# A change to a kernel

A Trainium2 kernel in raw Bass. Each change is traced through the code before it is run; then its result is given, and at the end why.

## The inputs

The reference program's inputs, by name, type and shape:

~~~text
L0_attn_x: float32 [2, 1024, 128]
L0_attn_Wq: float32 [128, 128]
L0_attn_Wk: float32 [128, 128]
L0_attn_Wv: float32 [128, 128]
L0_attn_Wf: float32 [128, 128]
L0_attn_bf: float32 [128]
L0_attn_Wg: float32 [128, 128]
L0_attn_Wout: float32 [128, 128]
L0_attn_gamma: float32 [128]
L0_attn_beta: float32 [128]
L0_ffn_W1: float32 [512, 128]
L0_ffn_b1: float32 [512]
L0_ffn_W2: float32 [128, 512]
L0_ffn_b2: float32 [128]
L1_attn_W_attn: float32 [128, 256]
L1_attn_b_attn: float32 [256]
L1_attn_W_k2: float32 [128, 128]
L1_attn_b_k2: float32 [128]
L1_attn_W_proj: float32 [128, 128]
L1_attn_b_proj: float32 [128]
L1_ffn_Wr: float32 [8, 128]
L1_ffn_br: float32 [8]
L1_ffn_W1: float32 [8, 512, 128]
L1_ffn_b1: float32 [8, 512]
L1_ffn_W2: float32 [8, 128, 512]
L1_ffn_b2: float32 [8, 128]
L2_attn_ln_gamma: float32 [128]
L2_attn_ln_beta: float32 [128]
L2_attn_Wq: float32 [128, 1024]
L2_attn_Wk: float32 [128, 1024]
L2_attn_Wv: float32 [128, 1024]
L2_attn_Wo: float32 [1024, 128]
L2_ffn_w_up: float32 [512, 128]
L2_ffn_w_down: float32 [128, 512]
L3_attn_lmlg: float32 [128]
L3_attn_theta: float32 [128]
L3_attn_last_conv_init: float32 [128]
L3_ffn_norm_g: float32 [128]
L3_ffn_norm_b: float32 [128]
L3_ffn_slot_g: float32 [128]
L3_ffn_slot_b: float32 [128]
L3_ffn_scale: float32 [1]
L3_ffn_slot_embeds: float32 [16, 64, 128]
L3_ffn_Wg: float32 [16, 128, 256]
L3_ffn_bg: float32 [16, 256]
L3_ffn_Wu: float32 [16, 128, 256]
L3_ffn_bu: float32 [16, 256]
L3_ffn_Wd: float32 [16, 256, 128]
L3_ffn_bd: float32 [16, 128]
~~~

## The kernel

This version passes the check below. Parts that the changes do not touch are left out, as marked.

~~~python
from contextlib import ExitStack
import numpy as np
import concourse.bass as bass
from concourse import mybir
F32 = mybir.dt.float32
F32R = mybir.dt.float32r
BF16 = mybir.dt.bfloat16
ALU = mybir.AluOpType
ACT = mybir.ActivationFunctionType
AX = mybir.AxisListType.X
P = 128
D = 128
BATCH, SEQ = 2, 1024
TOK = BATCH * SEQ
NT = TOK // P
# ... lines 16 to 18 left out
TPC = CH // P
DFF = 4 * D
MFF = DFF // P
# ... lines 22 to 24 left out
ds = bass.ds
class Stage:
# ... lines 27 to 35 left out
    def sb(self, name, shape, dt=F32):
        return self.stack.enter_context(self.nc.sbuf_tensor(f"{self.name}_{name}", shape, dt))
    def ps(self, name, shape, dt=F32):
        return self.stack.enter_context(self.nc.psum_tensor(f"{self.name}_{name}", shape, dt))
    def sem(self, name):
        self.sems.append(self.nc.alloc_semaphore(name=f"{self.name}_{name}"))
        return self.sems[-1]
class Chain:
    def __init__(self, eng, sem, first=0):
        self.eng, self.sem, self.first, self.n = eng, sem, first, 0
    def step(self, ins):
        ins.then_inc(self.sem, 1)
        self.n += 1
        self.eng.wait_ge(self.sem, self.first + self.n)
# ... lines 50 to 62 left out
def wait(eng, sem, value):
    if not (isinstance(value, int) and value <= 0):
        eng.wait_ge(sem, at_turn(value))
def per_token(col, width):
    n = col.shape[1]
    return col.unsqueeze(2).to_broadcast([P, n, width])
def per_feature(row, tiles):
    return row.unsqueeze(1).to_broadcast([P, tiles, row.shape[1]])
def normalise(nc, C, name, src, dst, dstT=None, again=None, gamma=None, beta=None, columns=None, tiles=NT, fetch=None):
    HALF = tiles // 2
    with Stage(nc, name) as S:
# ... lines 74 to 79 left out
        counted, measured, spread_ok, rooted, scaled = (S.sem("counted"), S.sem("measured"), S.sem("spread_ok"),
                                                        S.sem("rooted"), S.sem("scaled"))
        own, normed, turned_ok, stored = S.sem("own"), S.sem("normed"), S.sem("turned_ok"), S.sem("stored")
# ... lines 83 to 152 left out
class NextNorm:
    def __init__(self, C, S, X, xn, xnT, banks, again=None, columns=None, by_scalar=False, tag="n"):
        self.by_scalar, self.offset = by_scalar, S.sb(tag + "_offset", [P, NCH, TPC])
        self.moved, self.powered, self.finished = S.sem(tag + "_moved"), S.sem(tag + "_powered"), S.sem(tag + "_finished")
        self.C, self.X, self.xn, self.xnT, self.banks, self.again, self.columns = C, X, xn, xnT, banks, again, columns
# ... lines 158 to 160 left out
        self.counted, self.measured, self.spread_ok = S.sem(tag + "_counted"), S.sem(tag + "_measured"), S.sem(tag + "_spread_ok")
        self.rooted, self.joined, self.scaled = S.sem(tag + "_rooted"), S.sem(tag + "_joined"), S.sem(tag + "_scaled")
        self.normed, self.turned, self.stored = S.sem(tag + "_normed"), S.sem(tag + "_turned"), S.sem(tag + "_stored")
    def count(self, dve, n):
        ins = dve.bn_stats(self.stats[:, n, :], self.X[:, n, :])
        if n % TPC == TPC - 1:
            ins.then_inc(self.counted, 1)
    def sum_up(self, dve, g):
        dve.wait_ge(self.counted, g + 1)
# ... lines 170 to 203 left out
    def join(self, dve, g):
        if self.again == "rms":
            dve.wait_ge(self.rooted, g + 1)
            dve.scalar_tensor_tensor(out=self.factor[:, g, :], in0=self.roots[:, g, 1, :], scalar=RMS_EPS,
                                     in1=self.roots[:, g, 0, :], op0=ALU.mult, op1=ALU.add).then_inc(self.joined, 1)
            dve.wait_ge(self.joined, g + 1)
# ... lines 210 to 227 left out
    def apply(self, dve, n):
        g, k = n // TPC, n % TPC
        if k == 0:
            if self.again == "rms":
                dve.wait_ge(self.rooted, g + 1)
                dve.scalar_tensor_tensor(out=self.factor[:, g, :], in0=self.roots[:, g, 1, :], scalar=RMS_EPS,
                                         in1=self.roots[:, g, 0, :], op0=ALU.mult, op1=ALU.add).then_inc(self.joined, 1)
                dve.wait_ge(self.joined, g + 1)
# ... lines 236 to 244 left out
    def turn(self, pe, g):
# ... lines 246 to 250 left out
        for k in range(TPC):
            mm = pe.transpose(self.banks[g % len(self.banks)][:, k * P:(k + 1) * P], self.xn[:, g * TPC + k, :], self.C.ident[:, :])
        mm.then_inc(self.turned, 1)
    def store(self, act, g):
        act.wait_ge(self.turned, g + 1)
        at, bank = slice(g * CH, (g + 1) * CH), self.banks[g % len(self.banks)]
        if self.columns is None:
            act.copy(self.xnT[:, at], bank).then_inc(self.stored, 1)
# ... lines 259 to 265 stand in the diff
        sign = S.sb("sign", [P, NW, DFF])
        below = S.sb("below", [P, NW, DFF])
# ... lines 268 to 280 stand in the diff
            @block.sync
            def _(sp):
                def fetch_weights(k):
                    W1, W2, floor, up, down = weights[k]
                    sp.dma_start(raw[:, 2 * k, :].rearrange("p (m d) -> p m d", m=MFF),
                                 W1.rearrange("(m p) d -> p m d", p=P)).then_inc(w_loaded, 16)
                    sp.dma_start(raw[:, 2 * k + 1, :], W2).then_inc(w_loaded, 16)
                for k in range(len(weights)):
                    fetch_weights(k)
                for b in range(BATCH):
                    sp.dma_start(X[:, b * TPB:(b + 1) * TPB, :], I["L0_attn_x"][b].rearrange("(t p) d -> p t d", p=P)
# ... lines 292 to 300 stand in the diff
                chain = Chain(pool, made)
                chain.step(pool.memset(C.ident[:, :], 0.0))
                chain.step(pool.affine_select(out=C.ident[:, :], in_=C.ident[:, :], compare_op=ALU.not_equal,
                                              fill=1.0, base=0, pattern=[[-1, P]], channel_multiplier=1))
                chain.step(pool.memset(C.ones[:, :], 1.0))
                pool.iota(steps[:, :], pattern=[[-1, DIST0 + SEQ]], base=DIST0, channel_multiplier=1).then_inc(stepped, 1)
                pool.memset(C.zeros[:, :], 0.0)
                pool.memset(C.rms_eps[:, :], RMS_EPS)
# ... lines 309 to 318 stand in the diff
                    pool.memset(E.multiples[:, t:t + 1], float(t * P))
                for t in range(NSL):
                    pool.memset(E.tiles[:, t:t + 1], float(t))
                pool.memset(E.same[:, :, :], 1.0).then_inc(tabled, 1)
                pool.memset(E.before[:, :], 1.0).then_inc(tabled, 1)
                pool.wait_ge(tabled, 2)
                pool.memset(E.same[:, :, 0:1], 0.0)
                pool.affine_select(out=E.before[:, :], in_=E.before[:, :], compare_op=ALU.is_gt, fill=0.0, base=0,
                                   pattern=[[1, P]], channel_multiplier=-1)
            @block.vector
            def _(dve):
                chain = Chain(dve, own)
                dve.wait_ge(w_loaded, 16 * NW)
                for w in range(NW):
                    dve.tensor_reduce(rows[:, w:w + 1], raw[:, w, :], AX, ALU.add,
                                      apply_absolute_value=True).then_inc(summed, 1)
# ... lines 335 to 340 left out
                for w in range(NW):
                    dve.tensor_scalar(below[:, w, :], raw[:, w, :], neg_cut[:, w:w + 1], None, ALU.is_lt).then_inc(below_ok, 1)
# ... lines 343 to 350 left out
            def _(act):
                act.wait_ge(stepped, 1)
                act.copy(signed_steps[:, :], steps[:, :]).then_inc(signed, 1)
# ... lines 354 to 359 left out
            def _(pe):
                pe.wait_ge(made, 3)
                pe.wait_ge(summed, NW)
                pe.matmul(total[:, 0:NW], C.ones[:, :], rows[:, :], start=True, stop=True).then_inc(totalled, 1)
# ... lines 364 to 368 left out
def ffn(nc, C, name, X, xn, xnT, up, down, b1, b2, fetch=None):
    with Stage(nc, name) as S:
# ... lines 371 to 374 left out
        p_up = S.ps("p_up", [P, MFF, CH])
# ... lines 376 to 384 left out
        with nc.Block() as block:
# ... lines 386 to 448 left out
            def _(dve):
                def add(c):
                    tiles = slice(c * TPC, (c + 1) * TPC)
# ... lines 452 to 482 left out
def ffn_rms(nc, C, name, X, xn, xnT, up, down, fetch=None, make_aside=None, again=None, columns=None):
    G = NT // TPC
    with Stage(nc, name) as S:
# ... lines 486 to 490 left out
        p_up = [S.ps(f"p_up{k}", [P, CH]) for k in range(2)]
        p_turn = [S.ps(f"p_turn{k}", [P, CH]) for k in range(2)]
        p_out = [S.ps(f"p_out{k}", [P, CH]) for k in range(2)]
        x_high, x_low = S.sem("x_high"), S.sem("x_low")
        up_ready, gelu_done, squared = S.sem("up_ready"), S.sem("gelu_done"), S.sem("squared")
        turn_ready, copied, down_done, added = S.sem("turn_ready"), S.sem("copied"), S.sem("down_done"), S.sem("added")
# ... lines 497 to 621 left out
H, HD = 16, 8
# ... lines 623 to 638 left out
def scan_over_tokens(nc, C, S, G, E, W, bf, xnT, mixed):
# ... lines 640 to 652 left out
    p_out = S.ps("p_out", [P, SEQ])
# ... lines 654 to 656 left out
    scanned, summed, out_stored = S.sem("scanned"), S.sem("summed"), S.sem("out_stored")
# ... lines 658 to 666 left out
    with nc.Block() as block:
        @block.tensor
        def _(pe):
# ... lines 670 to 680 left out
            def raw(entry):
# ... lines 682 to 745 left out
        def _(dve):
# ... lines 747 to 756 left out
            for s in range(STEPS_OF):
# ... lines 758 to 768 left out
                wait(dve, summed, s - 1)
# ... lines 770 to 772 left out
def gate_and_project(nc, C, X, xn, xnT, mixed, Wg, Wout):
    G = NT // TPC
    with Stage(nc, "gate") as S:
# ... lines 776 to 785 left out
        with nc.Block() as block:
# ... lines 787 to 830 left out
            def _(dve):
# ... lines 832 to 853 left out
                gated(G - 1)
                for g in range(2, G):
                    add(g)
# ... lines 857 to 863 stand in the diff
        self.W2T = S.sb("W2T", [P, NEXP, MFF, D])
        self.b1 = S.sb("b1", [P, NEXP * MFF])
        self.b2 = S.sb("b2", [P, NEXP * D])
        self.WrT = S.sb("WrT", [P, NEXP])
        self.br = S.sb("br", [P, NEXP])
        self.rank = S.sb("rank", [P, NEXP])
        self.before = S.sb("before", [P, P])
# ... lines 871 to 879 stand in the diff
        sp.dma_start(raw1[:, two, :, :].rearrange("p e m d -> p (e m) d"),
                     I["L1_ffn_W1"][two].rearrange("e (m p) d -> p (e m) d", p=P)).then_inc(E.fetched, 16)
        sp.dma_start(raw2[:, two, :], I["L1_ffn_W2"][two].rearrange("e d f -> d e f")).then_inc(E.fetched, 16)
    sp.dma_start(E.b1[:, :], I["L1_ffn_b1"].rearrange("e (m p) -> p (e m)", p=P), allow_slow_non_contiguous=True
                 ).then_inc(E.fetched, 16)
    sp.dma_start(E.b2[:, :], I["L1_ffn_b2"].rearrange("e d -> (e d)").partition_broadcast(P)).then_inc(E.fetched, 16)
    sp.dma_start(E.WrT[:, :], I["L1_ffn_Wr"].rearrange("e d -> d e"), allow_slow_non_contiguous=True).then_inc(E.fetched, 16)
    sp.dma_start(E.br[:, :], I["L1_ffn_br"].partition_broadcast(P)).then_inc(E.fetched, 16)
TWO_PI = (6.28125, 0.0019350051879882812, 3.0199159819567e-07)
ROUND = 1.5 * 2.0 ** 23
class ResonatorNumbers:
    def __init__(self, C, S):
        self.C = C
        self.gamma, self.turns, self.angle = (S.sb(f"r_{n}", [P, 1]) for n in ("gamma", "turns", "angle"))
        self.cosine = S.sb("r_cosine", [P, 1])
        self.own, self.own_act, self.decayed, self.reduced, self.cos_done = (
            S.sem(f"r_{n}") for n in ("own", "own_act", "decayed", "reduced", "cos_done"))
    def scalar(self, act):
        chain, gamma = Chain(act, self.own_act), self.gamma
# ... lines 899 to 902 left out
    def reduce_angle(self, dve):
        chain, turns, angle, theta = Chain(dve, self.own), self.turns, self.angle, self.C.res_columns[:, 1:2]
# ... lines 905 to 913 left out
        dve.tensor_scalar(angle[:, :], angle[:, :], -1.0, float(np.pi / 2), ALU.mult, ALU.add).then_inc(self.reduced, 1)
        self.steps = chain.n
    def join(self, dve):
        chain, gamma, last = Chain(dve, self.own, self.steps), self.gamma, self.C.res_columns[:, 2:3]
# ... lines 918 to 923 left out
        chain.step(dve.tensor_tensor(gamma[:, :], gamma[:, :], gamma[:, :], ALU.mult))
        chain.step(dve.scalar_tensor_tensor(out=past1, in0=past1, scalar=2.0, in1=gamma[:, :], op0=ALU.mult, op1=ALU.subtract))
        chain.step(dve.tensor_tensor(past1, past1, last, ALU.mult))
# ... lines 927 to 936 stand in the diff
        first = S.sb("first", [P, NT])
        pick = S.sb("pick", [P, NEXP, NT])
        upto = S.sb("upto", [P, NEXP, NT])
# ... lines 940 to 942 left out
        used = S.sb("used", [P, NEXP])
        ends = S.sb("ends", [P, NEXP])
        begins = S.sb("begins", [P, NEXP])
# ... lines 946 to 960 stand in the diff
        p_weights = S.ps("p_weights", [P, 2, DFF])
        p_out = S.ps("p_out", [P, 2, CH])
        numbers = ResonatorNumbers(C, S) if raw is None else None
# ... lines 964 to 1016 stand in the diff
                    wait(pe, whole_done, j - 1)
                    wait(pe, w1_ready, j + 1)
                    for m in range(MFF):
                        mm = pe.matmul(p_up[j % 2][:, m * P:(m + 1) * P], w1[j % 2][:, m * P:(m + 1) * P],
                                       xT[:, j * P:(j + 1) * P], start=True, stop=True)
                    mm.then_inc(up_ready, 1)
                def turn_weights(e):
                    p = p_out if e % 2 else p_weights
                    wait(pe, first_stored, e - 1)
                    wait(pe, second_stored, e - 1)
                    for w in range(2):
                        for m in range(MFF):
                            block_of = raw[0][:, e, m, :] if w == 0 else raw[1][:, e, m * P:(m + 1) * P]
                            mm = pe.transpose(p[:, w, m * P:(m + 1) * P], block_of, C.ident[:, :])
                    mm.then_inc(weights_turned, 1)
                def down(j):
# ... lines 1033 to 1039 left out
                pe.wait_ge(E.fetched, 16 * (NEXP + 4))
                for t in range(NT):
                    mm = pe.matmul(p_x[0][:, t * NEXP:(t + 1) * NEXP], xnT[:, t * P:(t + 1) * P], E.WrT[:, :],
                                   start=True, stop=True)
                mm.then_inc(logits_ready, 1)
                pe.wait_ge(summed, 1)
                pe.matmul(p_up[1][:, 0:NEXP], C.ones[:, :], upto[:, :, NT - 1], start=True, stop=True).then_inc(totals, 1)
                pe.wait_ge(summed, 2)
                pe.matmul(p_up[0][:, 0:P], E.before[:, :], pick[:, :, :].rearrange("p e t -> p (e t)"), start=True, stop=False)
# ... lines 1049 to 1055 stand in the diff
                pe.wait_ge(owned, 1)
# ... lines 1057 to 1068 stand in the diff
                for g in range(NT // TPC):
                    norm.turn(pe, g)
            @block.scalar
            def _(act):
                def store_x(g):
# ... lines 1074 to 1082 stand in the diff
                    for e in range(NEXP):
                        act.wait_ge(weights_turned, e + 1)
                        act.copy(E.W1T[:, e, :], (p_out if e % 2 else p_weights)[:, 0, :]).then_inc(first_stored, 1)
                act.wait_ge(owned, 1)
                owners = [act.value_load(owner_index[0:1, j:j + 1], min_val=0, max_val=NEXP - 1) for j in range(NSL)]
                def bring_w1(j):
                    wait(act, first_stored, NEXP if raw is not None else 0)
                    wait(act, up_ready, j - 1)
                    act.copy(w1[j % 2][:, :], E.W1T[:, ds(owners[j], 1), :].rearrange("p e f -> p (e f)")).then_inc(w1_ready, 1)
# ... lines 1092 to 1106 stand in the diff
                    if g:
                        norm.store(act, g - 1)
                norm.store(act, NT // TPC - 1)
            @block.vector
            def _(dve):
                chain = Chain(dve, own)
                dve.wait_ge(logits_ready, 1)
                chain.step(dve.tensor_tensor(logits[:, :, :], p_x[0][:, 0:NT * NEXP].rearrange("p (t e) -> p t e", e=NEXP),
                                             per_feature(E.br[:, :], NT), ALU.add))
                chain.step(dve.tensor_reduce(best[:, :], logits[:, :, :], AX, ALU.max))
                chain.step(dve.tensor_tensor(tied[:, :, :], logits[:, :, :], per_token(best[:, :], NEXP), ALU.is_equal))
                chain.step(dve.tensor_tensor(tied[:, :, :], tied[:, :, :], per_feature(E.rank[:, :], NT), ALU.mult))
                chain.step(dve.tensor_reduce(first[:, :], tied[:, :, :], AX, ALU.max))
                chain.step(dve.tensor_tensor(pick[:, :, :].rearrange("p e t -> p t e"), tied[:, :, :],
                                             per_token(first[:, :], NEXP), ALU.is_equal))
                dve.tensor_tensor_scan(upto[:, :, :].rearrange("p e t -> p (e t)"), E.same[:, :, :].rearrange("p e t -> p (e t)"),
                                       pick[:, :, :].rearrange("p e t -> p (e t)"), 0.0, ALU.mult, ALU.add).then_inc(summed, 1)
                dve.wait_ge(summed, 1)
                dve.tensor_tensor(earlier[:, :, :], upto[:, :, :], pick[:, :, :], ALU.subtract).then_inc(summed, 1)
                dve.wait_ge(totals, 1)
                chain.step(dve.tensor_copy(count[:, :], p_up[1][:, 0:NEXP]))
                chain.step(dve.tensor_tensor(more[:, :, :], count[:, :].unsqueeze(2).to_broadcast([P, NEXP, NT]),
                                             E.multiples[:, :].unsqueeze(1).to_broadcast([P, NEXP, NT]), ALU.is_gt))
# ... lines 1130 to 1146 stand in the diff
                    numbers.join(dve)
                if raw is not None:
                    for e in range(NEXP):
# ... lines 1150 to 1157 stand in the diff
                                      p_up[j % 2][:, :].rearrange("p (m t) -> p m t", t=P),
                                      E.b1[:, ds(owners[j] * MFF, MFF)].unsqueeze(2).to_broadcast([P, MFF, P]), ALU.add
# ... lines 1160 to 1167 stand in the diff
                    if j + 1 < NSL:
                        add_bias(j + 1)
                    if j:
                        finish(j - 1)
                finish(NSL - 1)
# ... lines 1173 to 1187 left out
KR = len(PAIRS) * HD
NM = 2
KM = KR + NM
QH = 4
# ... lines 1192 to 1213 left out
def stacked_attention_mixer(nc, C, I, X, xn, xnT):
    with Stage(nc, "mix1") as M:
        parts = {n: nc.dram_tensor(f"mix1_{n}", [NP, HD, UNITS, SEQ], BF16, kind="Internal") for n in ("q", "k", "k2")}
# ... lines 1217 to 1219 left out
        Y = [both[:, n, :, :] for n in range(2)]
# ... lines 1221 to 1231 left out
def send_parts(sp, parts, splits, name, n, b, sent):
    for a in range(NP):
        sp.dma_start(parts[name][a, :, b * H:(b + 1) * H, :].rearrange("d h s -> h d s"),
                     splits[n][:, a * TOK + b * SEQ:a * TOK + (b + 1) * SEQ]).then_inc(sent, 16)
def project_and_split(nc, C, I, xn, xnT, parts, V, splits, late_sent, sets, out_bias, shifted, masks, halves, ident16):
    PAIR = float(np.array([0x3F803F80], np.uint32).view(np.float32)[0])
    SCALE = float(HD) ** -0.5
    with Stage(nc, "mix1_proj") as S:
# ... lines 1240 to 1248 left out
        loaded, biased, shifted_ok, cleared = S.sem("loaded"), S.sem("biased"), S.sem("shifted_ok"), S.sem("cleared")
        ready, stored, split = S.sem("ready"), S.sem("stored"), S.sem("split")
        own, rest_ready = S.sem("own"), S.sem("rest_ready")
        sent, masked, ones_set = S.sem("sent"), S.sem("masked"), S.sem("ones_set")
        with nc.Block() as block:
            @block.sync
            def _(sp):
# ... lines 1256 to 1259 left out
                sp.dma_start(bias[:, 2:3], I["L1_attn_b_k2"].unsqueeze(1)).then_inc(loaded, 16)
# ... lines 1261 to 1269 left out
                sp.wait_ge(sent, 16 * NP * 2)
# ... lines 1271 to 1275 left out
                sp.wait_ge(sent, 16 * NP * 3)
# ... lines 1277 to 1314 left out
            def _(pool):
# ... lines 1316 to 1322 left out
                for i in range(2):
                    rows = slice(i * 64, (i + 1) * 64)
                    for half in range(2):
                        pool.affine_select(out=halves[rows, half, :], in_=halves[rows, half, :], compare_op=ALU.not_equal,
                                           fill=1.0, base=64 * half, pattern=[[-1, P]], channel_multiplier=1)
                        for form in range(3):
                            pool.affine_select(out=masks[rows, form, half, :], in_=masks[rows, form, half, :],
                                               compare_op=ALU.is_ge, fill=-BIG, base=64 * half - min(form, 1),
                                               pattern=[[-1, P]], channel_multiplier=1).then_inc(masked, 1)
# ... lines 1332 to 1353 left out
def causal_attention(nc, C, X, parts, splits, late_sent, k2_sent, sets, out_bias, V, Y, shifted, masks, halves, ident16):
# ... lines 1355 to 1364 left out
    SLOT = {entry: k for k, entry in enumerate(x for x in ORDER if x[0] in "STY")}
    with Stage(nc, "mix1_a") as S:
# ... lines 1367 to 1384 left out
        with nc.Block() as block:
# ... lines 1386 to 1410 left out
            def _(pool):
                def mask(m, n):
# ... lines 1413 to 1415 left out
                    ins = pool.affine_select(out=e[:, buf, :, 0:P], in_=e[:, buf, :, 0:P], compare_op=ALU.is_ge, fill=0.0,
                                             base=-strict, pattern=[[0, QH], [1, P]], channel_multiplier=-1)
# ... lines 1418 to 1422 left out
                def errors(m):
                    b, h0 = m * QH // H, m * QH % H
                    tiles, cols = slice(b * TPB, (b + 1) * TPB), slice(h0 * HD, (h0 + QH) * HD)
# ... lines 1426 to 1439 left out
            def _(pe):
# ... lines 1441 to 1443 left out
                def scores(m, s):
# ... lines 1445 to 1447 left out
                    slot = free_slot(("S", s, m))
                    n, w = m % SETS, min((g + 1) * P - c * CH, CH)
                    form = 0 if m < QUADS else 2 if g else 1
                    for j in (0, 1) if pair is None else (pair,):
                        at = j * w if pair is None else 0
                        for i in range(2):
                            rows = slice(i * 64, i * 64 + KR)
                            mm = pe.matmul(slot[:, i, at:at + w], q[rows, n, j, g * P:(g + 1) * P],
                                           k_[rows, n, j, c * CH:c * CH + w], start=True, stop=False, skip_group_check=True)
                        if (c == 1) == (g >= TPC):
                            for half in range(2):
                                for i in range(2):
                                    rows = slice(i * 64, i * 64 + 64)
# ... lines 1461 to 1464 left out
                def turn_max(m):
                    wait(pe, max_split, m + 1)
                    slot = free_slot(("T", 0, m))
                    pe.transpose(slot[:, 0, 0:P // 2].bitcast(BF16), max_all[:, :], ident16[:, :]).then_inc(slot_filled, 1)
                def exp_scores(m, i):
# ... lines 1470 to 1475 left out
                    rows = slice(j % 2 * 64, j % 2 * 64 + KM)
# ... lines 1477 to 1494 left out
                def turn_result(m, qc):
                    wait(pe, y_copied, m * 2 + qc + 2)
                    slot = free_slot(("Y", qc, m))
# ... lines 1498 to 1532 left out
            def _(dve):
                def maximum(m, s):
# ... lines 1535 to 1537 left out
                    slot = p_s[SLOT["S", s, m] % 2]
# ... lines 1539 to 1566 left out
                def divide(m, qc):
# ... lines 1568 to 1573 left out
                    tiles = slice(b * TPB + qc * TPC, b * TPB + (qc + 1) * TPC)
# ... lines 1575 to 1589 left out
def project_out(nc, C, I, X, xn, xnT, Y):
    G = NT // TPC
    with Stage(nc, "mix1_out") as S:
# ... lines 1593 to 1595 left out
        p_out = S.ps("p_out", [P, 2, CH])
        p_norm = S.ps("p_norm", [P, 2, CH])
        norm = NextNorm(C, S, X, xn, xnT, [p_norm[:, k, :] for k in range(2)], by_scalar=True)
        loaded, cleared, summed = S.sem("loaded"), S.sem("cleared"), S.sem("summed")
# ... lines 1600 to 1701 left out
        weights = [S.sb(f"weights{k}", [P, SEQ]) for k in range(3)]
# ... lines 1703 to 1707 left out
        p_x = S.ps("p_x", [P, CH])
# ... lines 1709 to 2065 left out
SLOT = 64
# ... lines 2067 to 2069 left out
MSF = SFF // P
# ... lines 2071 to 2073 left out
        self.raw = S.sb("raw", [P, ST, D])
# ... lines 2075 to 2080 left out
        self.early, self.fetched = S.sem("early"), S.sem("fetched")
# ... lines 2082 to 2093 left out
        self.C, self.E, self.se_parts = C, E, se_parts
# ... lines 2095 to 2098 left out
        self.counted, self.measured, self.spread_ok = S.sem("slot_counted"), S.sem("slot_measured"), S.sem("slot_spread_ok")
# ... lines 2100 to 2103 left out
        E, C = self.E, self.C
# ... lines 2105 to 2133 left out
        E, C = self.E, self.C
# ... lines 2135 to 2147 left out
        E = self.E
# ... lines 2149 to 2165 left out
def soft_moe_ffn(nc, C, E, name, X, xn, xnT, se_parts, out=None):
# ... lines 2167 to 2173 left out
def softmax_apply(nc, C, name, into, X, xn, xnT, x_parts, se_parts, slotsT, eout, again=False, out=None):
# ... lines 2175 to 2189 left out
    with Stage(nc, name) as S:
# ... lines 2191 to 2194 left out
        rows = S.sb("rows", [P, 2 * TPC, D])
# ... lines 2196 to 2381 left out
def slot_experts(nc, C, E, name, slotsT, eout):
    K = 4
    with Stage(nc, name) as S:
        gate = [S.sb(f"gate{k}", [P, MSF, P]) for k in range(K)]
        hidden = [S.sb(f"hidden{k}", [P, MSF, P]) for k in range(K)]
        p_up = [S.ps(f"p_up{k}", [P, 2, MSF, P]) for k in range(K)]
        p_out = [S.ps(f"p_out{k}", [P, CH]) for k in range(2)]
# ... lines 2389 to 2393 left out
        with nc.Block() as block:
            @block.tensor
            def _(pe):
                pe.wait_ge(E.fetched, 16 * SLOT_FETCHES)
                def up(e):
# ... lines 2399 to 2404 left out
                def down(t):
# ... lines 2406 to 2432 left out
            def _(dve):
                dve.wait_ge(E.fetched, 16 * SLOT_FETCHES)
                def finish(t):
                    wait(dve, down_done, t + 1)
                    dve.tensor_tensor(eout[:, :, t, :], p_out[t % 2][:, 0:BATCH * D].rearrange("p (b d) -> p b d", d=D),
                                      E.bd[:, t, :].unsqueeze(1).to_broadcast([P, BATCH, D]), ALU.add).then_inc(stored, 1)
# ... lines 2439 to 2448 left out
def build_program(nc, I, out):
    with ExitStack() as stack:
        class C:
            pass
        def sb(name, shape, dt=F32):
            return stack.enter_context(nc.sbuf_tensor(name, shape, dt))
        C.ident = sb("ident", [P, P])
        C.ones = sb("ones", [P, P])
        C.zeros = sb("zeros", [P, P])
        C.half = sb("half", [P, NT])
        C.neg_half = sb("neg_half", [P, NT])
        C.rms_eps = sb("rms_eps", [P, NT])
        C.neg_one = sb("neg_one", [P, NT])
        X = sb("X", [P, NT, D])
        xn = sb("xn", [P, NT, D])
# ... lines 2464 to 2467 left out
        b1, b2 = sb("ffn0_b1", [P, MFF]), sb("ffn0_b2", [D, 1])
        C.scale = sb("scale", [P, 1])
        all_columns = sb("columns", [P, len(COLUMNS)])
        C.columns, C.norm_columns, C.slot_columns = all_columns[:, 0:2], all_columns[:, 2:4], all_columns[:, 4:6]
        C.res_columns, C.res = all_columns[:, 6:9], sb("res", [P, 3])
        C.mix_columns = all_columns[:, 9:11]
        C.dist = sb("dist", [P, DIST0 + SEQ])
        pairs = ([(b1[:, :], I["L0_ffn_b1"].rearrange("(m p) -> p m", p=P)), (b2[:, :], I["L0_ffn_b2"].unsqueeze(1)),
                (C.scale[:, :], I["L3_ffn_scale"].partition_broadcast(P))]
             + [(all_columns[:, n:n + 1], I[r].unsqueeze(1)) for n, r in enumerate(COLUMNS)])
        def layer_norm(name, **kw):
            normalise(nc, C, name, X, xn, xnT, **kw)
        up2, down2 = sb("ffn2_up", [P, DFF], F32R), sb("ffn2_down", [P, MFF, D], F32R)
        with Stage(nc, "moe") as M:
# ... lines 2482 to 2491 stand in the diff
                    fetch_scan(sp, I, G)
                    fetch_experts(sp, I, E, raw1, raw2)
                ffn(nc, C, "ffn0a", X, xn, xnT, up, down, b1, b2[:, 0:1], fetch=fetch_ahead)
                gated_scan_mixer(nc, C, G, E, X, xn, xnT)
                ffn(nc, C, "ffn0b", X, xn, xnT, up, down, b1, b2[:, 0:1])
                moe_ffn(nc, C, E, "moe_a", X, xn, xnT, raw=(raw1, raw2))
# ... lines 2498 to 2538 left out
~~~

## The check

Each version is built for the chip and then run in the instruction-level simulator with its race detector on. The run must end, and the outputs must be finite and agree with the reference within bounds. A version can fail by a data race, a semaphore race, a deadlock, NaN or inf, wrong values, a read of memory that it has not written, or a refusal by the build. The simulator fills memory that was never written with NaN and refuses most reads of bytes that still belong to an earlier tile.

## Change 1, to the kernel above

~~~diff
--- before.py
+++ after.py
@@ -259,7 +259,7 @@
         else:
             act.activation(self.xnT[:, at], bank, ACT.Identity, bias=self.columns[:, 1:2], scale=self.columns[:, 0:1]
                            ).then_inc(self.stored, 1)
-def begin(nc, C, I, E, blank, weights, pairs, X):
+def begin(nc, C, I, E, weights, pairs, X):
     NW = 2 * len(weights)
     with Stage(nc, "begin") as S:
         raw = S.sb("raw", [P, NW, DFF])
@@ -268,13 +268,14 @@
         rows = S.sb("rows", [P, NW])
         cut = S.sb("cut", [P, NW])
         neg_cut = S.sb("neg_cut", [P, NW])
+        counted = S.sb("counted", [P, P + NT + NSL], mybir.dt.int32)
         steps = S.sb("steps", [P, DIST0 + SEQ], mybir.dt.int32)
         signed_steps = S.sb("signed_steps", [P, DIST0 + SEQ])
         stepped, signed = S.sem("stepped"), S.sem("signed")
         total = S.ps("total", [P, CH])
         turned = S.ps("turned", [P, NW, DFF])
         w_loaded, loaded, made = S.sem("w_loaded"), S.sem("loaded"), S.sem("made")
-        cleared, numbered, tabled = S.sem("cleared"), S.sem("numbered"), S.sem("tabled")
+        numbered, tabled = S.sem("numbered"), S.sem("tabled")
         own, summed, totalled = S.sem("own"), S.sem("summed"), S.sem("totalled")
         below_ok, signed_ok, turned_ok = S.sem("below_ok"), S.sem("signed_ok"), S.sem("turned_ok")
         with nc.Block() as block:
@@ -292,9 +293,6 @@
                                  ).then_inc(loaded, 16)
                 for dst, src in pairs:
                     sp.dma_start(dst, src, allow_slow_non_contiguous=True).then_inc(loaded, 16)
-                sp.wait_ge(numbered, 1)
-                for n in "ab":
-                    sp.dma_start(E.rows[n].rearrange("(j p) w -> p j w", p=P), blank[:, :, :]).then_inc(E.blanked, 16)
                 sp.wait_ge(loaded, 16 * (BATCH + len(pairs)))
             @block.gpsimd
             def _(pool):
@@ -309,10 +307,12 @@
                 pool.memset(C.neg_half[:, :], -0.5)
                 pool.memset(C.half[:, :], 0.5)
                 pool.memset(C.neg_one[:, :], -1.0)
-                pool.memset(blank[:, :, :], 0.0).then_inc(cleared, 1)
-                pool.wait_ge(cleared, 1)
-                pool.iota(blank[:, :, D].bitcast(mybir.dt.int32), pattern=[[P, NSL]], base=TOK, channel_multiplier=1
+                pool.iota(counted[:, 0:P], pattern=[[1, P]], base=0, channel_multiplier=0).then_inc(numbered, 1)
+                pool.iota(counted[:, P:P + NT], pattern=[[P, NT]], base=1, channel_multiplier=1).then_inc(numbered, 1)
+                pool.iota(counted[:, P + NT:P + NT + NSL], pattern=[[P, NSL]], base=TOK + 1, channel_multiplier=1
                           ).then_inc(numbered, 1)
+                pool.wait_ge(numbered, 3)
+                pool.tensor_copy(E.counted[:, :], counted[:, :])
                 for e in range(NEXP):
                     pool.memset(E.rank[:, e:e + 1], float(NEXP - e))
                 for t in range(NT):
@@ -857,7 +857,6 @@
                 norm.finish(dve)
 NEXP = 8
 NSL = (TOK + NEXP * (P - 1)) // P
-ROW = D + 1
 class Experts:
     def __init__(self, nc, S):
         self.W1T = S.sb("W1T", [P, NEXP, DFF])
@@ -871,9 +870,12 @@
         self.same = S.sb("same", [P, NEXP, NT])
         self.multiples = S.sb("multiples", [P, NT])
         self.tiles = S.sb("tiles", [P, NSL])
-        self.rows = {n: nc.dram_tensor(f"moe_{n}_rows", [NSL * P, ROW], F32, kind="Internal") for n in "ab"}
+        self.rows = {n: nc.dram_tensor(f"moe_{n}_rows", [TOK, D], F32, kind="Internal") for n in "ab"}
+        self.counted = S.sb("counted", [P, P + NT + NSL])
+        self.place, self.token = self.counted[:, 0:P], self.counted[:, P:P + NT]
+        self.nobody = self.counted[:, P + NT:P + NT + NSL]
         self.results = nc.dram_tensor("moe_results", [TOK + NSL * P, D], F32, kind="Internal")
-        self.fetched, self.blanked = S.sem("fetched"), S.sem("blanked")
+        self.fetched = S.sem("fetched")
 def fetch_experts(sp, I, E, raw1, raw2):
     for e in range(0, NEXP, 2):
         two = slice(e, e + 2)
@@ -927,10 +929,19 @@
 def moe_ffn(nc, C, E, name, X, xn, xnT, raw=None, again=None):
     U32, I32 = mybir.dt.uint32, mybir.dt.int32
     rows, results = E.rows[name[-1]], E.results
-    GROUP = 4
+    GROUP, RING = 4, 8
     LOADS = -(-NSL // GROUP)
     with Stage(nc, name) as S:
-        sent_rows = S.sb("sent_rows", [P, NT, ROW])
+        nearest = S.sb("nearest", [P, NT])
+        tile_of = S.sb("tile_of", [P, NT])
+        within = S.sb("within", [P, NT])
+        in_place = S.sb("in_place", [P, NT, P])
+        in_tile = S.sb("in_tile", [P, NT, NSL])
+        number = S.sb("number", [P, NSL])
+        empty = S.sb("empty", [P, NSL])
+        goal = S.sb("goal", [P, NSL])
+        from_index = S.sb("from_index", [P, NSL], U32)
+        to_index = S.sb("to_index", [P, NSL], U32)
         logits = S.sb("logits", [P, NT, NEXP])
         best = S.sb("best", [P, NT])
         tied = S.sb("tied", [P, NT, NEXP])
@@ -946,15 +957,14 @@
         offset = S.sb("offset", [P, NEXP])
         place = S.sb("place", [P, NEXP, NT])
         slot = S.sb("slot", [P, NT])
-        slot_index = S.sb("slot_index", [P, NT], U32)
         begun = S.sb("begun", [1, NSL, NEXP])
         owner = S.sb("owner", [1, NSL])
         owner_index = S.sb("owner_index", [1, NSL + 1], I32)
-        x_rows = S.sb("x_rows", [P, NSL, ROW])
+        x_rows = S.sb("x_rows", [P, NSL, D])
         xT = S.sb("xT", [P, NSL * P])
         whole = [S.sb(f"whole{k}", [P, DFF]) for k in range(2)]
         hidden = [S.sb(f"hidden{k}", [P, DFF]) for k in range(2)]
-        result = [S.sb(f"result{k}", [P, D]) for k in range(4)]
+        result = [S.sb(f"result{k}", [P, D]) for k in range(RING)]
         y = S.sb("y", [P, NT, D])
         p_x = [S.ps(f"p_x{k}", [P, CH]) for k in range(2)]
         p_up = [S.ps(f"p_up{k}", [P, CH]) for k in range(2)]
@@ -964,53 +974,48 @@
         norm, added = NextNorm(C, S, X, xn, xnT, [p_weights[:, k, :] for k in range(2)], again, by_scalar=True), S.sem("added")
         w1, w1_ready = [S.sb(f"w1_{k}", [P, DFF]) for k in range(2)], S.sem("w1_ready")
         weights_turned, first_stored, second_stored = S.sem("weights_turned"), S.sem("first_stored"), S.sem("second_stored")
-        numbered, logits_ready, own, picked, summed = (S.sem("numbered"), S.sem("logits_ready"), S.sem("own"),
-                                                       S.sem("picked"), S.sem("summed"))
-        totals, ranks, copied, slotted, owned = (S.sem("totals"), S.sem("ranks"), S.sem("copied"), S.sem("slotted"),
-                                                 S.sem("owned"))
-        scattered, x_loaded, x_turned, x_stored = (S.sem("scattered"), [S.sem(f"x_loaded{k}") for k in range(LOADS)],
+        logits_ready, own, picked, summed = S.sem("logits_ready"), S.sem("own"), S.sem("picked"), S.sem("summed")
+        totals, ranks, owned = S.sem("totals"), S.sem("ranks"), S.sem("owned")
+        x_loaded, x_turned, x_stored = ([S.sem(f"x_loaded{k}") for k in range(LOADS)],
                                                    S.sem("x_turned"), S.sem("x_stored"))
         up_ready, whole_done, hidden_done = S.sem("up_ready"), S.sem("whole_done"), S.sem("hidden_done")
         out_ready, result_done = S.sem("out_ready"), S.sem("result_done")
         y_loaded = [S.sem(f"y_loaded{g}") for g in range(NT // TPC)]
-        returned = [S.sem(f"returned{k}") for k in range(4)]
+        returned = [S.sem(f"returned{k}") for k in range(RING)]
+        sent, tables, joined, indexed = S.sem("sent"), S.sem("tables"), S.sem("table_joined"), S.sem("indexed")
         with nc.Block() as block:
             @block.sync
             def _(sp):
-                sp.wait_ge(scattered, 16 * NT)
-                for g in range(LOADS):
-                    js = slice(g * GROUP, min((g + 1) * GROUP, NSL))
-                    sp.dma_start(x_rows[:, js, :], rows[js.start * P:js.stop * P, :].rearrange("(j p) w -> p j w", p=P)
-                                 ).then_inc(x_loaded[g], 16)
-                for k in range(4):
-                    sp.wait_ge(returned[k], 16 * len(range(k, NSL, 4)))
+                sp.dma_start(rows.rearrange("(t p) d -> p t d", p=P), xn[:, :, :]).then_inc(sent, 16)
+                for k in range(RING):
+                    sp.wait_ge(returned[k], 16 * len(range(k, NSL, RING)))
                 for g in range(NT // TPC):
                     sp.dma_start(y[:, g * TPC:(g + 1) * TPC, :],
                                  results[g * CH:(g + 1) * CH, :].rearrange("(t p) d -> p t d", p=P)).then_inc(y_loaded[g], 16)
             @block.gpsimd
             def _(pool):
-                pool.iota(sent_rows[:, :, D].bitcast(I32), pattern=[[P, NT]], base=0, channel_multiplier=1
-                          ).then_inc(numbered, 1)
-                pool.wait_ge(numbered, 1)
-                pool.wait_ge(E.blanked, 32)
-                pool.wait_ge(copied, NT // TPC)
-                pool.wait_ge(slotted, 1)
-                for t in range(NT):
-                    pool.indirect_dma_start(rows[:, :], bass.IndirectOffsetOnAxis(ap=slot_index[:, t:t + 1], axis=0),
-                                            sent_rows[:, t, :], None).then_inc(scattered, 16)
+                def gather(j):
+                    pool.indirect_dma_start(x_rows[:, j, :], None, rows[:, :], bass.IndirectOffsetOnAxis(
+                        ap=from_index[:, j:j + 1], axis=0)).then_inc(x_loaded[j // GROUP], 16)
+                pool.wait_ge(sent, 16)
+                pool.wait_ge(indexed, 2)
+                for j in range(3 * GROUP):
+                    gather(j)
                 for j in range(NSL):
+                    if j + 3 * GROUP < NSL:
+                        gather(j + 3 * GROUP)
                     pool.wait_ge(result_done, j + 1)
-                    pool.indirect_dma_start(results[:, :], bass.IndirectOffsetOnAxis(
-                        ap=x_rows[:, j, D:ROW].bitcast(U32), axis=0), result[j % 4][:, :], None).then_inc(returned[j % 4], 16)
+                    pool.indirect_dma_start(results[:, :], bass.IndirectOffsetOnAxis(ap=to_index[:, j:j + 1], axis=0),
+                                            result[j % RING][:, :], None).then_inc(returned[j % RING], 16)
                 for g in range(NT // TPC):
                     norm.factors(pool, g)
             @block.tensor
             def _(pe):
                 def turn_x(g):
-                    pe.wait_ge(x_loaded[g], 16)
+                    pe.wait_ge(x_loaded[g], 16 * len(range(g * GROUP, min((g + 1) * GROUP, NSL))))
                     wait(pe, x_stored, g - 1)
                     for j in range(g * GROUP, min((g + 1) * GROUP, NSL)):
-                        mm = pe.transpose(p_x[g % 2][:, j % GROUP * P:(j % GROUP + 1) * P], x_rows[:, j, 0:D], C.ident[:, :])
+                        mm = pe.transpose(p_x[g % 2][:, j % GROUP * P:(j % GROUP + 1) * P], x_rows[:, j, :], C.ident[:, :])
                     mm.then_inc(x_turned, 1)
                 def up(j):
                     wait(pe, x_stored, j // GROUP + 1)
@@ -1049,7 +1054,14 @@
                 pe.matmul(p_up[0][:, 0:P], C.ones[:, :], earlier[:, :, :].rearrange("p e t -> p (e t)"), start=False, stop=True
                           ).then_inc(ranks, 1)
                 if raw is not None:
-                    for e in range(NEXP):
+                    for e in range(2):
+                        turn_weights(e)
+                pe.wait_ge(tables, 2)
+                for t in range(NT):
+                    mm = pe.matmul(p_up[1][:, 0:NSL], in_place[:, t, :], in_tile[:, t, :], start=(t == 0), stop=(t == NT - 1))
+                mm.then_inc(joined, 1)
+                if raw is not None:
+                    for e in range(2, NEXP):
                         turn_weights(e)
                     wait(pe, first_stored, NEXP)
                     wait(pe, second_stored, NEXP)
@@ -1057,12 +1069,11 @@
                 owners = [pe.value_load(owner_index[0:1, j:j + 1], min_val=0, max_val=NEXP - 1) for j in range(NSL)]
                 turn_x(0)
                 up(0)
-                turn_x(1)
                 for j in range(NSL):
                     if j + 1 < NSL:
                         up(j + 1)
-                    if j % GROUP == 1 and j // GROUP + 2 < LOADS:
-                        turn_x(j // GROUP + 2)
+                    if j % GROUP == 1 and j // GROUP + 1 < LOADS:
+                        turn_x(j // GROUP + 1)
                     if j:
                         down(j - 1)
                 down(NSL - 1)
@@ -1074,9 +1085,6 @@
                     act.wait_ge(x_turned, g + 1)
                     js = slice(g * GROUP * P, min((g + 1) * GROUP, NSL) * P)
                     act.copy(xT[:, js], p_x[g % 2][:, 0:js.stop - js.start]).then_inc(x_stored, 1)
-                for g in range(NT // TPC):
-                    t = slice(g * TPC, (g + 1) * TPC)
-                    act.copy(sent_rows[:, t, 0:D], xn[:, t, :]).then_inc(copied, 1)
                 if numbers is not None:
                     numbers.scalar(act)
                 if raw is not None:
@@ -1092,15 +1100,14 @@
                 bring_w1(0)
                 bring_w1(1)
                 store_x(0)
-                store_x(1)
                 for j in range(NSL):
                     act.wait_ge(whole_done, j + 1)
                     wait(act, out_ready, j - 1)
                     act.activation(hidden[j % 2][:, :], whole[j % 2][:, :], ACT.Relu).then_inc(hidden_done, 1)
                     if j + 2 < NSL:
                         bring_w1(j + 2)
-                    if j % GROUP == 1 and j // GROUP + 2 < LOADS:
-                        store_x(j // GROUP + 2)
+                    if j % GROUP == 1 and j // GROUP + 1 < LOADS:
+                        store_x(j // GROUP + 1)
                 for g in range(NT // TPC):
                     if g < NT // TPC - 1:
                         norm.apply_scalar(act, g)
@@ -1130,17 +1137,33 @@
                 chain.step(dve.tensor_reduce(used[:, :], more[:, :, :], AX, ALU.add))
                 chain.step(dve.tensor_tensor_scan(ends[:, :], C.ones[:, 0:NEXP], used[:, :], 0.0, ALU.mult, ALU.add))
                 chain.step(dve.tensor_tensor(begins[:, :], ends[:, :], used[:, :], ALU.subtract))
+                chain.step(dve.tensor_tensor(begun[:, :, :], E.tiles[0:1, :].unsqueeze(2).to_broadcast([1, NSL, NEXP]),
+                                             begins[0:1, :].unsqueeze(1).to_broadcast([1, NSL, NEXP]), ALU.is_ge))
+                chain.step(dve.tensor_reduce(owner[:, :], begun[:, :, :], AX, ALU.add))
+                dve.tensor_scalar(owner_index[:, 0:NSL], owner[:, :], -1.0, None, ALU.add).then_inc(owned, 1)
                 chain.step(dve.tensor_scalar(offset[:, :], begins[:, :], float(P), None, ALU.mult))
                 dve.wait_ge(ranks, 1)
                 chain.step(dve.tensor_tensor(place[:, :, :], p_up[0][:, 0:P].rearrange("p (e t) -> p e t", e=NEXP),
                                              offset[:, :].unsqueeze(2).to_broadcast([P, NEXP, NT]), ALU.add))
                 chain.step(dve.tensor_tensor(place[:, :, :], place[:, :, :], pick[:, :, :], ALU.mult))
                 chain.step(dve.tensor_reduce(slot[:, :], place[:, :, :].rearrange("p e t -> p t e"), AX, ALU.add))
-                dve.tensor_copy(slot_index[:, :], slot[:, :]).then_inc(slotted, 1)
-                chain.step(dve.tensor_tensor(begun[:, :, :], E.tiles[0:1, :].unsqueeze(2).to_broadcast([1, NSL, NEXP]),
-                                             begins[0:1, :].unsqueeze(1).to_broadcast([1, NSL, NEXP]), ALU.is_ge))
-                chain.step(dve.tensor_reduce(owner[:, :], begun[:, :, :], AX, ALU.add))
-                dve.tensor_scalar(owner_index[:, 0:NSL], owner[:, :], -1.0, None, ALU.add).then_inc(owned, 1)
+                chain.step(dve.tensor_scalar(nearest[:, :], slot[:, :], 1.0 / P, -(P - 1) / (2.0 * P), ALU.mult, ALU.add))
+                chain.step(dve.tensor_scalar(nearest[:, :], nearest[:, :], ROUND, None, ALU.add))
+                chain.step(dve.tensor_scalar(tile_of[:, :], nearest[:, :], -ROUND, None, ALU.add))
+                chain.step(dve.scalar_tensor_tensor(out=within[:, :], in0=tile_of[:, :], scalar=-float(P), in1=slot[:, :],
+                                                    op0=ALU.mult, op1=ALU.add))
+                chain.step(dve.tensor_tensor(in_tile[:, :, :], per_token(tile_of[:, :], NSL), per_feature(E.tiles[:, :], NT),
+                                             ALU.is_equal))
+                dve.tensor_tensor(in_tile[:, :, :], in_tile[:, :, :], per_token(E.token, NSL), ALU.mult).then_inc(tables, 1)
+                dve.tensor_tensor(in_place[:, :, :], per_token(within[:, :], P), per_feature(E.place, NT), ALU.is_equal
+                                  ).then_inc(tables, 1)
+                dve.wait_ge(joined, 1)
+                dve.tensor_scalar(number[:, :], p_up[1][:, 0:NSL], -1.0, None, ALU.add)
+                chain.step(dve.tensor_scalar(empty[:, :], p_up[1][:, 0:NSL], 0.0, None, ALU.is_equal))
+                dve.tensor_scalar(from_index[:, :], number[:, :], 0.0, None, ALU.max).then_inc(indexed, 1)
+                chain.step(dve.tensor_tensor(empty[:, :], empty[:, :], E.nobody, ALU.mult))
+                chain.step(dve.tensor_tensor(goal[:, :], empty[:, :], number[:, :], ALU.add))
+                dve.tensor_copy(to_index[:, :], goal[:, :]).then_inc(indexed, 1)
                 dve.wait_ge(owned, 1)
                 if numbers is not None:
                     numbers.reduce_angle(dve)
@@ -1150,8 +1173,9 @@
                         dve.wait_ge(weights_turned, e + 1)
                         dve.tensor_copy(E.W2T[:, e, :, :].rearrange("p m d -> p (m d)"), (p_out if e % 2 else p_weights)[:, 1, :]
                                         ).then_inc(second_stored, 1)
-                owners = [dve.value_load(owner_index[0:1, j:j + 1], min_val=0, max_val=NEXP - 1) for j in range(NSL)]
+                owners = []
                 def add_bias(j):
+                    owners.append(dve.value_load(owner_index[0:1, j:j + 1], min_val=0, max_val=NEXP - 1))
                     dve.wait_ge(up_ready, j + 1)
                     wait(dve, hidden_done, j - 1)
                     dve.tensor_tensor(whole[j % 2][:, :].rearrange("p (m t) -> p m t", t=P),
@@ -1160,8 +1184,8 @@
                                       ).then_inc(whole_done, 1)
                 def finish(j):
                     dve.wait_ge(out_ready, j + 1)
-                    wait(dve, returned[j % 4], 16 * (j // 4))
-                    dve.tensor_tensor(result[j % 4][:, :], p_out[:, j % 2, 0:D], E.b2[:, ds(owners[j] * D, D)], ALU.add
+                    wait(dve, returned[j % RING], 16 * (j // RING))
+                    dve.tensor_tensor(result[j % RING][:, :], p_out[:, j % 2, 0:D], E.b2[:, ds(owners[j] * D, D)], ALU.add
                                       ).then_inc(result_done, 1)
                 add_bias(0)
                 for j in range(NSL):
@@ -2482,10 +2506,9 @@
             E = Experts(nc, M)
             with Stage(nc, "ffn0") as S:
                 up, down = S.sb("up", [P, DFF], F32R), S.sb("down", [P, MFF, D], F32R)
-                blank = S.sb("blank", [P, NSL, ROW])
                 raw1, raw2 = S.sb("raw1", [P, NEXP, MFF, D]), S.sb("raw2", [P, NEXP, DFF])
                 G = ScanWeights(S)
-                begin(nc, C, I, E, blank, [(I["L0_ffn_W1"], I["L0_ffn_W2"], 1e-8, up, down),
+                begin(nc, C, I, E, [(I["L0_ffn_W1"], I["L0_ffn_W2"], 1e-8, up, down),
                                            (I["L2_ffn_w_up"], I["L2_ffn_w_down"], 0.0, up2, down2)], pairs, X)
                 layer_norm("ln0a")
                 def fetch_ahead(sp):
~~~

### Trace

1. Hunks, in order:
   - `begin` loses `blank` and `cleared`. It gains an int32 `counted` [128, 167], and SP loses its wait and blanking DMAs.
   - Pool in `begin` runs three iotas, waits `numbered` 3, and copies into `E.counted`.
   - `ROW` goes. `E.rows` becomes [TOK, D], `E.counted` with three views appears, and `blanked` goes.
   - `moe_ffn` gets table buffers, two index tiles, `RING = 8`, and new semaphores `sent`, `tables`, `joined`, `indexed`.
   - SP stores xn to `rows`. Pool gathers with `from_index` and scatters with `to_index`.
   - PE gets a joining matmul into `p_up[1]`, with `turn_weights` split around it and `turn_x` moved one group later.
   - ACT drops the xn copies and moves `store_x`.
   - DVE moves the owner computation earlier, builds the tables, loads owners lazily, and rings by 8.
   - The call site drops `blank`.

2. Constants: NSL = (2048 + 8·127)//128 = 23, NT = 16, LOADS = 6, with groups of 4,4,4,4,4,3. `counted` is 128 + 16 + 23 = 167 wide. The place view holds 0..127, the token view 1 + p + 128t, and the nobody view 2049 + p + 128j.

3. Are the counters written before use? Pool's iotas each increment `numbered`; `pool.wait_ge(numbered, 3)` precedes `pool.tensor_copy(E.counted[:, :], counted[:, :])`. The copy turns int32 into F32 in SBUF, with values below 2^24. It covers all 167 columns and carries no increment, like the `E.rank`, `E.multiples` and `E.tiles` memsets after it in that block; its reader is in a later stage's block. The end of the stage is not printed, but `E.tiles` and `E.multiples` cross by the same boundary.

4. Does the rounding give the right tile? `slot` is 128·tile + w. The first step gives tile + w/128 − 127/256, a multiple of 1/256. At w = 0 the excess is −0.496, at w = 127 it is +0.496. Adding ROUND = 12582912 in a separate instruction lands where fp32 spacing is 1, so it rounds to tile; subtracting returns it exactly. `within` is then w. For slot 2943 the tile is 22 and w is 127. The arithmetic closes.

5. Table shapes: `in_tile` is [128,16,23] from `per_token(tile_of, 23)` and `per_feature(E.tiles, 16)`, then multiplied by `per_token(E.token, 23)`. `in_place` is [128,16,128]. The matmul contracts tokens on partitions: out[w, j] sums token + 1 over tokens in that place, accumulated over t = 0..15 with start only at 0. Each slot has at most one token, so the value is token + 1 or exactly 0. The 23 fp32 columns fit one bank.

6. Are the indices legal? For an occupied slot, `number` is the token, `empty` is 0, and both indices equal the token. For an empty one, `number` is −1, `from_index` is max(−1, 0) = 0, and goal is −1 + 2049 + p + 128j, whose largest value is 2048 + 2943 = 4991. `results` has 2048 + 2944 = 4992 rows. Row 0 is a finite token, and its copies end in unread rows. No NaN and no overrun.

7. `number` is written with no increment. Does a reader outrun it? The next instruction, on `empty`, is a `chain.step`, so DVE waits for it before `from_index` reads `number`. The Trainium skill's PSUM page states that VectorE's queue is strict FIFO, so the later completion covers the earlier one. `empty` and `goal` are chained; both increments of `indexed` precede Pool's `wait_ge(indexed, 2)`.

8. `p_up[1]` reuse: `totals` writes it, DVE copies it to `count` under the chain, and the join matmul waits `tables` 2, which DVE issues later. DVE reads the join after `joined` 1. The next PE write there is `up(1)`, which waits `x_stored` 1; that needs turn_x(0), hence 64 on `x_loaded[0]`, hence gathers issued after `indexed` 2. Those follow both PSUM reads. `up(0)` and the `place` read of `p_up[0]` are ordered by the same path, so moving `owned` before `ranks` opens nothing.

9. Can PE and DVE lock up over the split? turn_weights(0) and (1) wait values −1 and 0, which `wait` skips. They write `p_weights` and `p_out`, separate from `p_up`. `tables` depends on `totals` and `ranks`, both already issued by PE. turn_weights(2) waits for one first and one second store; DVE reaches its stores after `joined`, issued before turn_weights(2). ACT stores without needing tables. No cycle.

10. The gather semaphores: four DMAs share `x_loaded[g]`. The DMA page warns that partial counts of shared semaphores mean nothing. The only wait is `16 * len(range(...))`, 64 for groups 0 to 4 and 48 for group 5, which is every increment. `sent` counts one DMA, and Pool waits 16 before reading `rows`.

11. Pipeline trips. At j = 1 PE does up(2), turn_x(1), down(0); ACT's iteration 1 does relu, bring_w1(3), store_x(1). At j = 3 up(4) needs `x_stored` 2, supplied by that store. At j = 9, turn_x(3) needs gathers 12..15; gather 15 is issued at Pool trip 3 after `result_done` 3, which follows down(2) from PE trip 3. At j = 17, turn_x(5) needs gather 22, issued at Pool trip 10 after result 10. Progress holds. `p_x[0]` at turn_x(2) waits `x_stored` 1.

12. Ring of 8: finish(8) waits `returned[0]` at 16 and finish(16) at 32. The next scatter on one semaphore is issued only after its `result_done`, so two never overlap. SP's final waits are 48 for k = 0..6 and 32 for k = 7, all 23 scatters, before loading y.

13. Does the xn store race with norm's rewrite of xn? Pool waited `sent`, then gathers feed PE and so on to y and `norm`, so the rewrite follows the read. Owners on DVE: add_bias(j+1) appends before finish(j−1), so `owners[j−1]` exists. The loads come after `dve.wait_ge(owned, 1)`.

14. Space: in_place 8192, in_tile 1472, four more results 2048, and about 650 of small tiles, replace sent_rows 8256, about 156 elsewhere, and blank 11868 in the outer stage; `E.counted` adds 668. Where the outer stage is open the total shrinks; elsewhere growth is about 4.6 KB, with raw tiles not needed.

15. Weighing: no printed line leaves a fault. The riskiest new access is the join's reuse of `p_up[1]` before `up(1)`, closed by the route from `indexed` through the gathers to `x_stored`. The stage boundary and some moe lines are left out, a small remaining doubt. The forecast is that the run ends with agreeing values.

Verdict before the run: it passes the check (chance of passing: 88 in 100).

### Result

The version passed the check.

## Why change 1 passed

A near version deadlocked:

~~~text
DeadlockException: Deadlock detected!
simulate(): machine quiescent with 6 timeline(s) still parked — deadlock:
  Core 0: PL waits for DVE, DVE waits for PE, PE waits for PL.
  Core 0: PL is stuck at I-2163 (RegisterMove, just before kernel.py:1008): moe_a_result_done (Sem138) is 0 and must be >= 1. DVE I-4220 (TensorTensor, kernel.py:1190) would add 1, but comes 1 instruction after I-32708, where DVE is stuck; 22 more instructions would add to it.
[cut]
~~~

From that version to this one:

~~~diff
--- before.py
+++ after.py
@@ -1000,9 +1000,9 @@
                 pool.wait_ge(sent, 16)
                 pool.wait_ge(indexed, 2)
-                for j in range(2 * GROUP):
+                for j in range(3 * GROUP):
                     gather(j)
                 for j in range(NSL):
-                    if j + 2 * GROUP < NSL:
-                        gather(j + 2 * GROUP)
+                    if j + 3 * GROUP < NSL:
+                        gather(j + 3 * GROUP)
                     pool.wait_ge(result_done, j + 1)
                     pool.indirect_dma_start(results[:, :], bass.IndirectOffsetOnAxis(ap=to_index[:, j:j + 1], axis=0),
@@ -1070,10 +1070,9 @@
                 turn_x(0)
                 up(0)
-                turn_x(1)
                 for j in range(NSL):
                     if j + 1 < NSL:
                         up(j + 1)
-                    if j % GROUP == 1 and j // GROUP + 2 < LOADS:
-                        turn_x(j // GROUP + 2)
+                    if j % GROUP == 1 and j // GROUP + 1 < LOADS:
+                        turn_x(j // GROUP + 1)
                     if j:
                         down(j - 1)
@@ -1102,5 +1101,4 @@
                 bring_w1(1)
                 store_x(0)
-                store_x(1)
                 for j in range(NSL):
                     act.wait_ge(whole_done, j + 1)
@@ -1109,6 +1107,6 @@
                     if j + 2 < NSL:
                         bring_w1(j + 2)
-                    if j % GROUP == 1 and j // GROUP + 2 < LOADS:
-                        store_x(j // GROUP + 2)
+                    if j % GROUP == 1 and j // GROUP + 1 < LOADS:
+                        store_x(j // GROUP + 1)
                 for g in range(NT // TPC):
                     if g < NT // TPC - 1:
~~~

The easiest place to break is the loop that Pool, PE and DVE form. Pool issues a later gather only after `pool.wait_ge(result_done, j + 1)`. DVE makes that count in `finish`, after PE's `down`, and PE may first be held in `turn_x` by `x_loaded`.

In the near version Pool issued gathers 0 to 7, then gather 8 in trip 0, then waited for `result_done` 1. PE at j = 1 called `turn_x(2)`, which needs all of gathers 8 to 11 (64), ahead of `down(0)`. The message has Pool stuck with `moe_a_result_done` at 0, DVE one instruction before the TensorTensor, and "PE waits for PL". It does not name PE's wait; likely it is `x_loaded[2]`.

Here `for j in range(3 * GROUP)` issues gathers 0 to 11 first, and `turn_x(j // GROUP + 1)` asks for group 2 only at j = 5. Group 3 at j = 9 needs gather 15, issued once `result_done` is 3, and `down(2)` left PE at j = 3. By this count either change alone breaks the cycle, the second taken with its matching `turn_x(1)` and `store_x` lines (not run).

The rule comes from code and message: a group's gathers must not wait on a result whose `down` stands behind that group's `turn_x` on PE.

On a chip. No chip run of this version is shown, and a pass in the simulator leaves that open.

The trace in hindsight. Step 11 decided it: gather 15 before j = 9 and gather 22 before j = 17 recount correctly. It did not test the gathers of group 2, the group on which the near version stopped. They are 8 to 11, all inside the first 12, and `turn_x(2)` comes at j = 5, so that gap closes.

Step 12's totals, 48 for k = 0 to 6 and 32 for k = 7, hold.

Step 3 and the end of step 14 rested on left-out lines: the stage boundary and part of the allocations. The pass settles both for the simulator and the build.

To carry over. When one engine prefetches a fixed number of loads and then waits for results before issuing more, compare, for the first group beyond the prefetch, the result its last load waits on with the results the consumer has already issued before asking for that group.
